# A change to a kernel

A Trainium2 kernel in raw Bass. Each change is traced through the code before it is run; then its result is given, and at the end why.

## The inputs

From the reference program:

~~~python
kernel_name = 'mk_vit_tower_d1_tok_img768_r4_9559c4'
~~~

The reference program's inputs, by name, type and shape:

~~~text
x: float32 [64, 4, 96, 96]
L0_tok_ln1_g: float32 [4096]
L0_tok_ln1_b: float32 [4096]
L0_tok_W_proj: float32 [4096, 192]
L0_tok_b_proj: float32 [192]
L0_tok_ln2_g: float32 [192]
L0_tok_ln2_b: float32 [192]
L0_attn_Wq: float32 [192, 384]
L0_attn_Wk: float32 [192, 384]
L0_attn_Wv: float32 [192, 192]
L0_attn_lambda_p: float32 [12, 1, 1]
L0_attn_Wo: float32 [192, 192]
L0_attn_bo: float32 [192]
L0_ffn_w_fc: float32 [768, 192]
L0_ffn_b_fc: float32 [768]
L0_ffn_w_proj: float32 [192, 768]
L0_ffn_b_proj: float32 [192]
L0_ffn_alpha_e: float32 [3]
L0_ffn_alpha_r: float32 [3]
~~~

## The kernel

This version passes the check below. Parts that the changes do not touch are left out, as marked.

~~~python
from contextlib import ExitStack
import concourse.bass as bass
from concourse import mybir
F32 = mybir.dt.float32
F32R = mybir.dt.float32r
ALU = mybir.AluOpType
ACT = mybir.ActivationFunctionType
AX_X = mybir.AxisListType.X
P = 128
PATCH = 32
CH = 4
D1 = CH * PATCH * PATCH
HID = 192
# ... lines 14 to 17 left out
def vit_block(nc, x, ln1_g, ln1_b, W_proj, b_proj, ln2_g, ln2_b, Wq, Wk, Wv, lambda_p, Wo, bo,
              w_fc, b_fc, w_out, b_out, alpha_e, alpha_r, out):
    B, _, IMG, _ = x.shape
    SIDE = IMG // PATCH
    NTOK = SIDE * SIDE
    BH = 32
    HALVES = B // BH
    TILES = HALVES * SIDE
    TT = SIDE * BH
    HEADS = lambda_p.shape[0]
    DH = HID // HEADS
    HQ = P // BH
    HPG = HEADS // HQ
    GW = HPG * DH
    G5 = 5
    KC = 16
    NK = D1 // P
    WC = 8
    NWC = NK // WC
    YW = 2 * HID + 2
    LO = HID + 2
    KH = HID // 2
    SSQ = 400
# ... lines 41 to 46 stand in the diff
            return ctx.enter_context(nc.sbuf_tensor(name, shape, dt))
        def sem(name):
# ... lines 49 to 68 stand in the diff
        st = sb("st", [TT, 32])
        t1 = sb("t1", [TT, HID])
        t2 = sb("t2", [TT, HID])
        h0 = sb("h0", [TT, TILES, HID])
# ... lines 73 to 79 stand in the diff
        sc = sb("sc", [P, 2, NTOK * NTOK * HPG])
        pr = sb("pr", [P, 2, NTOK * NTOK * HPG])
        mx = sb("mx", [P, 2 * NTOK, HPG])
        lam = sb("lam", [P, 2, HPG])
        oc = sb("oc", [P, NTOK, GW])
        hT2 = sb("hT2", [KH, 2, HT])
        w0T = sb("w0T", [KH, 2, FF])
        w1T = sb("w1T", [P, MT, HID])
        brow = sb("brow", [MT, P])
        b0 = sb("b0", [P, MT])
        al = sb("al", [P, 6])
# ... lines 91 to 97 stand in the diff
        ps = ctx.enter_context(nc.psum_tensor("ps", [P, 8, 512], F32))
        Y = [ps[:, 0, :], ps[:, 1, :]]
        QK = [ps[:, 2, :], ps[:, 3, :]]
        TR = ps[:, 4, :]
        WOB = [ps[:, 5, :], ps[:, 7, :]]
        PB, PSM = ps[:, 7, :], ps[:, 6, :]
        PREP = [ps[:, 0, :], ps[:, 1, :], ps[:, 6, :], ps[:, 7, :]]
        OTB = [ps[:, 0, :], ps[:, 1, :], ps[:, 6, :]]
        rows_in, w_in = sem("rows_in"), [sem(f"w_in{c}") for c in range(NWC)]
        x_in = [sem(f"x_in{i}") for i in range(2)]
        bc_in, wqkv_in, wo_in, ffn_in = sem("bc_in"), sem("wqkv_in"), sem("wo_in"), sem("ffn_in")
        small_in = sem("small_in")
        at_in = [sem(f"at_in{i}") for i in range(HALVES)]
        out_done = sem("out_done")
        zeroed, ident_ok, sel_ok, ones_ok, msk_ok = (sem("zeroed"), sem("ident_ok"), sem("sel_ok"),
                                                     sem("ones_ok"), sem("msk_ok"))
        rows_ok = sem("rows_ok")
        rowsT_ok, gb_ok, betaW_ok = sem("rowsT_ok"), sem("gb_ok"), sem("betaW_ok")
        wg_ok, wh_ok, wl_ok = sem("wg_ok"), sem("wh_ok"), sem("wl_ok")
        xT_ok, xh_ok, xl_ok, sq_ok = sem("xT_ok"), sem("xh_ok"), sem("xl_ok"), sem("sq_ok")
        chunk_done, y_ok, y_read = sem("chunk_done"), sem("y_ok"), sem("y_read")
        var_ok, std_ok = sem("var_ok"), sem("std_ok")
        hn_ok, tr_ok, hT_ok, qkv_ps_ok, qkv_ok = (sem("hn_ok"), sem("tr_ok"), sem("hT_ok"),
                                                  sem("qkv_ps_ok"), sem("qkv_ok"))
        sc_ok, exp_ok, oc_ok, oT_ps_ok, oT_ok = (sem("sc_ok"), sem("exp_ok"), sem("oc_ok"),
                                                 sem("oT_ps_ok"), sem("oT_ok"))
        wo_ps_ok, h1_ok = sem("wo_ps_ok"), sem("h1_ok")
        hn2_ok, tr2_ok, hT2_ok = sem("hn2_ok"), sem("tr2_ok"), sem("hT2_ok")
        fc_ok, gelu_ok, pj_ok, res_ok = sem("fc_ok"), sem("gelu_ok"), sem("pj_ok"), sem("res_ok")
        prep_ps, prep_sb, wsc_ok, w1_ok, b0_ok = (sem("prep_ps"), sem("prep_sb"), sem("wsc_ok"),
# ... lines 128 to 134 stand in the diff
            for c in cs:
                eng.dma_start(xn[c * BH:(c + 1) * BH, t % 2, :],
                              x[half * BH:(half + 1) * BH, c, hrow * PATCH:(hrow + 1) * PATCH, :]
                              .rearrange("b p v -> b (p v)")).then_inc(x_in[t % 2], 16)
        def load_w(eng, k, cs):
            wv = W_proj.rearrange("(p q c) n -> c q p n", q=PATCH, c=CH)
# ... lines 141 to 146 stand in the diff
            sp.dma_start(rows[:, 1, :], ln1_b.rearrange("(p k) -> p k", k=P)).then_inc(rows_in, 16)
            load_w(sp, 0, (0, 1))
            load_x(sp, 0, (0, 1))
            for k in range(1, NWC):
# ... lines 151 to 162 stand in the diff
                sp.dma_start(lam[g * BH:(g + 1) * BH, 0, :],
# ... lines 164 to 175 stand in the diff
                    sp.wait_ge(sq_ok, SIDE * (t + 1))
                    load_x(sp, t + 2, range(CH))
                if t + 2 == TILES:
                    sp.wait_ge(xT_ok, 2 * (t + 1))
                    sp.wait_ge(sq_ok, SIDE * (t + 1))
                    sp.dma_start(wfc, w_fc.rearrange("(t p) e -> p t e", p=P)).then_inc(ffn_in, 16)
                    sp.dma_start(wpj, w_out.rearrange("(k e) h -> e k h", k=2)).then_inc(ffn_in, 16)
                if t >= 1:
                    send_heads(t - 1)
            send_heads(TILES - 1)
            for t in range(TILES):
                sp.wait_ge(res_ok, t + 1)
                half, hrow = t // SIDE, t % SIDE
                for w in range(SIDE):
                    sp.dma_start(out[half * BH:(half + 1) * BH, hrow * SIDE + w, :],
                                 h0[w * BH:(w + 1) * BH, t, :]).then_inc(out_done, 16)
            sp.wait_ge(out_done, 16 * SIDE * TILES)
        @block.gpsimd
        def _(pool):
            pool.memset(ident[:, :], 0.0).then_inc(zeroed, 1)
            pool.wait_ge(zeroed, 1)
            pool.affine_select(out=ident[:, :], in_=ident[:, :], compare_op=ALU.not_equal, fill=1.0, base=0,
                               pattern=[[-1, P]], channel_multiplier=1).then_inc(ident_ok, 1)
            pool.memset(msk[:, :, :, :], 1.0).then_inc(zeroed, 1)
            pool.wait_ge(zeroed, 2)
            for i, e in enumerate(EMBED):
# ... lines 202 to 222 stand in the diff
            for k, e1 in enumerate(EMBED):
                v = wfc[:, :, e0:e1]
# ... lines 225 to 230 stand in the diff
                v = w1T[:, :, e0:e1]
# ... lines 232 to 244 stand in the diff
            def sqrt_():
                lns[0] += 1
                act.wait_ge(var_ok, lns[0])
                act.activation(st[:, 17:18], st[:, 16:17], ACT.Sqrt).then_inc(std_ok, 1)
            def split_high(t, kc):
                c = 2 * t + kc
# ... lines 251 to 257 stand in the diff
                for w in range(SIDE):
                    if SIDE * t + w:
                        act.wait_ge(sq_ok, SIDE * t + w)
                    act.activation(squares.rearrange("p (r q) -> p r q", q=PATCH), v[:, w], ACT.Square,
                                   accum_out=ssq[:, SIDE * t + w:SIDE * t + w + 1]).then_inc(sq_ok, 1)
            def hT_copy(t):
                act.wait_ge(tr_ok, t + 1)
                act.activation(hT[:, :, :].rearrange("p k t -> p (k t)"), TR[0:KH, 0:2 * TT],
                               ACT.Copy).then_inc(hT_ok, 1)
# ... lines 267 to 288 stand in the diff
            square(1)
            for t in range(TILES):
                for _ in range(3):
                    sqrt_()
                if t >= 1:
                    qkv_copy(t - 1)
                if t + 2 < TILES:
                    split_high(t + 2, 0)
                hT_copy(t)
                if t + 2 < TILES:
                    split_high(t + 2, 1)
                    square(t + 2)
                if t == TILES - 1:
                    qkv_copy(t)
            for i in range(8):
                act.wait_ge(prep_ps, i + 1)
                src = PREP[i % 4]
                if i < 4:
                    a, n = (0, 4 * P) if i % 2 == 0 else (4 * P, 2 * P)
                    act.activation(w0T[:, i // 2, a:a + n], src[0:KH, 0:n], ACT.Copy).then_inc(prep_sb, 1)
                elif i < 7:
                    a = 2 * (i - 4)
                    act.activation(w1T[:, a:a + 2, :].rearrange("p t e -> p (t e)"), src[:, 0:2 * HID],
                                   ACT.Copy).then_inc(prep_sb, 1)
                else:
                    act.activation(b0[:, :], src[:, 0:MT], ACT.Copy).then_inc(prep_sb, 1)
            act.wait_ge(small_in, 16 * 7)
            act.activation(lam[:, 1, :], lam[:, 0, :], ACT.Exp).then_inc(lam_ok, 1)
            def exp_(half):
                act.wait_ge(sc_ok, half + 1)
                act.activation(pr[:, :, :].rearrange("p a b -> p (a b)"), sc[:, :, :].rearrange("p a b -> p (a b)"),
                               ACT.Exp, scale=SCALE).then_inc(exp_ok, 1)
            def post(half):
# ... lines 322 to 330 stand in the diff
                    act.activation(hT2[:, :, i * TT:(i + 1) * TT],
                                   TR[0:KH, 0:2 * TT].rearrange("p (k t) -> p k t", k=2),
                                   ACT.Copy).then_inc(hT2_ok, 1)
                act.wait_ge(b0_ok, 1)
                for m in range(MT):
                    act.wait_ge(fc_ok, MT * half + m + 1)
                    if half:
                        act.wait_ge(pj_ok, SIDE)
                    act.activation(gT[:, m, :], QK[m % 2][:, 0:HT], ACT.Gelu_apprx_tanh,
# ... lines 340 to 345 left out
        def _(dve):
            n = [0]
            def step(ins):
                n[0] += 1
                ins.then_inc(dve_step, 1)
                dve.wait_ge(dve_step, n[0])
            lns = [0]
            def rstd():
# ... lines 354 to 362 stand in the diff
                    w = KC * TT
                    dve.transpose(xT[:, kc, :], xn[:, t % 2, kc * w:(kc + 1) * w]).then_inc(xT_ok, 1)
            def row_norm(src):
                step(dve.bn_stats(st[:, 0:6], src))
                step(dve.bn_aggr(st[:, 6:8], st[:, 0:6]))
                dve.tensor_scalar(st[:, 16:17], st[:, 7:8], EPS, None, ALU.add).then_inc(var_ok, 1)
                rstd()
            def embed_norm(t):
# ... lines 371 to 380 stand in the diff
                                         in1=st[:, 9:10], op0=ALU.mult, op1=ALU.subtract).then_inc(var_ok, 1)
                step(dve.scalar_tensor_tensor(out=t1[:, :], in0=colsum[:, :], scalar=st[:, 8:9],
                                              in1=y[0:TT, 0:HID], op0=ALU.mult, op1=ALU.add))
                dve.tensor_tensor(t2[:, :], t1[:, :], y[0:TT, LO:YW], ALU.add).then_inc(y_read, 1)
                rstd()
                dve.wait_ge(y_read, t + 1)
                step(dve.scalar_tensor_tensor(out=t1[:, :], in0=t2[:, :], scalar=st[:, 18:19], in1=bias1[:, :],
                                              op0=ALU.mult, op1=ALU.add))
                row_norm(t1[:, :])
                step(dve.tensor_scalar(t2[:, :], t1[:, :], st[:, 6:7], st[:, 18:19], ALU.subtract, ALU.mult))
                step(dve.tensor_tensor(t1[:, :], t2[:, :], bc[:, 1, :], ALU.mult))
                step(dve.tensor_tensor(h0[:, t, :], t1[:, :], bc[:, 2, :], ALU.add))
                row_norm(h0[:, t, :])
                if t >= 2:
                    dve.wait_ge(tr_ok, t - 1)
# ... lines 396 to 411 stand in the diff
                s = by_row(sc[:, :, :])
                step(dve.tensor_reduce(mx[:, :, :], s.rearrange("p a m h -> p a h m"), AX_X, ALU.max))
                dve.tensor_tensor(s, s, mx[:, :, :].unsqueeze(2).to_broadcast([P, 2 * NTOK, NTOK, HPG]),
                                  ALU.subtract).then_inc(sc_ok, 1)
            def softmax_mix(half):
                e = by_row(pr[:, :, :])
                dve.wait_ge(exp_ok, half + 1)
                step(dve.tensor_reduce(mx[:, :, :], e.rearrange("p a m h -> p a h m"), AX_X, ALU.add))
                step(dve.reciprocal(mx[:, :, :], mx[:, :, :]))
                dve.wait_ge(lam_ok, 1)
                r1 = mx[:, NTOK:2 * NTOK, :]
                step(dve.tensor_tensor(r1, r1, lam[:, 1, :].unsqueeze(1).to_broadcast([P, NTOK, HPG]), ALU.mult))
# ... lines 424 to 441 stand in the diff
                dve.wait_ge(bo_ok, t + 1)
                dve.tensor_tensor(h0[:, t, :], h0[:, t, :], WOB[t % 2][0:TT, 0:HID], ALU.add).then_inc(h1_ok, 1)
                dve.wait_ge(h1_ok, t + 1)
                row_norm(h0[:, t, :])
                if t >= 2:
                    dve.wait_ge(tr2_ok, t - 1)
                dve.tensor_scalar(hn[:, t % 2, :], h0[:, t, :], st[:, 6:7], st[:, 18:19], ALU.subtract,
                                  ALU.mult).then_inc(hn2_ok, 1)
                dve.wait_ge(hn2_ok, t + 1)
            def ffn_residual(t):
                dve.wait_ge(pj_ok, t + 1)
                dve.wait_ge(fbadd_ok, t + 1)
                dve.tensor_tensor(h0[:, t, :], h0[:, t, :], WOB[t % 2][0:TT, 0:HID], ALU.add).then_inc(res_ok, 1)
# ... lines 455 to 475 stand in the diff
            dve.wait_ge(msk_ok, 9)
            for j in range(3):
                step(dve.tensor_scalar(msk[:, :, j, :], msk[:, :, j, :], al[:, 3 + j:4 + j], None, ALU.mult))
            step(dve.tensor_tensor(cf[:, :, :], msk[:, :, 0, :], msk[:, :, 1, :], ALU.add))
            step(dve.tensor_tensor(cf[:, :, :], cf[:, :, :], msk[:, :, 2, :], ALU.add))
            for i in range(3):
                step(dve.tensor_scalar(cf[:, i, :], cf[:, i, :], al[:, i:i + 1], None, ALU.mult))
            step(dve.tensor_tensor(cf[:, 1, :], cf[:, 1, :], cf[:, 2, :], ALU.add))
            dve.tensor_tensor(cf[:, 0, :], cf[:, 0, :], cf[:, 1, :], ALU.add).then_inc(cf_ok, 1)
            step(dve.tensor_reduce(cb[:, 0:1], al[:, 3:6], AX_X, ALU.add))
            step(dve.tensor_scalar(al[:, 0:3], al[:, 0:3], cb[:, 0:1], None, ALU.mult))
            step(dve.tensor_tensor(al[:, 1:2], al[:, 1:2], al[:, 2:3], ALU.add))
            step(dve.tensor_tensor(al[:, 0:1], al[:, 0:1], al[:, 1:2], ALU.add))
            e0 = 0
            for k, e1 in enumerate(EMBED):
                dve.tensor_scalar(bc[:, 4, e0:e1], bc[:, 4, e0:e1], al[0:TT, k:k + 1], None,
                                  ALU.mult).then_inc(fb_ok, 1)
                e0 = e1
            turn(2)
            embed_norm(1)
# ... lines 496 to 527 stand in the diff
                ffn_residual(t)
        @block.tensor
        def _(pe):
            pe.wait_ge(ident_ok, 1)
            pe.wait_ge(rows_ok, 1)
            for i in range(2):
                last = pe.transpose(TR[:, i * NK:(i + 1) * NK], rows2[:, i, :], ident[0:NK, 0:NK])
            last.then_inc(rowsT_ok, 1)
            pe.wait_ge(gb_ok, 1)
            for k in range(NK):
                if k % WC == 0:
                    pe.wait_ge(w_in[k // WC], 64)
                last = pe.matmul(PB[0:TT, 0:HID], gb[:, 1, k:k + 1].to_broadcast([P, TT]), wraw[:, k, :],
                                 start=(k == 0), stop=(k == NK - 1))
                if k % WC == WC - 1:
                    last.then_inc(betaW_ok, 1)
            def project(t, upto):
                y = Y[t % 2]
                for k in range(*upto):
                    c = 2 * t + k // KC
                    if k % KC == 0:
                        pe.wait_ge(xl_ok, c + 1)
# ... lines 550 to 564 stand in the diff
                pe.wait_ge(sq_ok, SIDE * (t + 1))
                pe.wait_ge(sel_ok, 1)
                for w in range(SIDE):
                    last = pe.matmul(Y[t % 2][w * BH:(w + 1) * BH, SSQ:SSQ + 1], sel[:, :],
                                     ssq[:, SIDE * t + w:SIDE * t + w + 1], start=True, stop=True)
                last.then_inc(y_ok, 1)
            def turn_rows(t):
                pe.wait_ge(hn_ok, t + 1)
                if t:
                    pe.wait_ge(hT_ok, t)
                for k in range(2):
                    last = pe.transpose(TR[0:KH, k * TT:(k + 1) * TT], hn[:, t % 2, k * KH:(k + 1) * KH],
                                        ident[0:TT, 0:TT])
                last.then_inc(tr_ok, 1)
            def heads(t):
                pe.wait_ge(hT_ok, t + 1)
                if t == 0:
                    pe.wait_ge(wqkv_in, 16 * 6)
                else:
                    pe.wait_ge(qkv_ok, t)
# ... lines 585 to 598 stand in the diff
                heads(t - 1)
            turn_rows(TILES - 1)
            heads(TILES - 1)
            pe.wait_ge(y_read, TILES)
            for i in range(8):
# ... lines 604 to 606 left out
                if i < 4:
# ... lines 608 to 610 left out
                    for j, m in enumerate(ts):
                        last = pe.transpose(dst[0:KH, j * P:(j + 1) * P],
                                            wfc[:, m, (i // 2) * KH:(i // 2 + 1) * KH], ident[:, :])
                elif i < 7:
                    for j in range(2):
                        m = 2 * (i - 4) + j
                        for k in range(2):
                            a = j * HID + k * KH
                            last = pe.transpose(dst[:, a:a + KH], wpj[:, k, m * P:(m + 1) * P], ident[0:KH, 0:KH])
                else:
                    pe.wait_ge(small_in, 16 * 7)
                    last = pe.transpose(dst[:, 0:MT], brow[:, :], ident[0:MT, 0:MT])
                last.then_inc(prep_ps, 1)
            def post(half):
                pe.wait_ge(oc_ok, half + 1)
                pe.wait_ge(prep_sb, 8)
                for i in range(3):
# ... lines 628 to 646 stand in the diff
                    pe.wait_ge(hn2_ok, t + 1)
                    if t:
                        pe.wait_ge(hT2_ok, t)
                    else:
                        pe.wait_ge(hT_ok, TILES)
                    for k in range(2):
                        last = pe.transpose(TR[0:KH, k * TT:(k + 1) * TT], hn[:, t % 2, k * KH:(k + 1) * KH],
                                            ident[0:TT, 0:TT])
                    last.then_inc(tr2_ok, 1)
                pe.wait_ge(hT2_ok, SIDE * (half + 1))
                for m in range(MT):
                    if m >= 2:
                        pe.wait_ge(gelu_ok, MT * half + m - 1)
                    elif half:
                        pe.wait_ge(gelu_ok, MT)
                    else:
                        pe.wait_ge(qkv_ok, TILES)
                    for k in range(2):
                        last = pe.matmul(QK[m % 2][:, 0:HT], w0T[:, k, m * P:(m + 1) * P], hT2[:, k, :],
                                         start=(k == 0), stop=(k == 1))
                    last.then_inc(fc_ok, 1)
                pe.wait_ge(gelu_ok, MT * (half + 1))
                pe.wait_ge(w1_ok, 3)
                for i in range(SIDE):
                    t = SIDE * half + i
                    pe.wait_ge(h1_ok, min(SIDE * (half + 1), t + 3))
                    if i >= 2:
                        pe.wait_ge(res_ok, t - 1)
                    for m in range(MT):
                        last = pe.matmul(WOB[t % 2][0:TT, 0:HID], gT[:, m, i * TT:(i + 1) * TT], w1T[:, m, :],
                                         start=(m == 0), stop=(m == MT - 1))
                    last.then_inc(pj_ok, 1)
# ... lines 679 to 684 left out
def kernel(**inputs):
# ... lines 686 to 691 left out
    for name in _INS:
        a = _np.ascontiguousarray(inputs[name])
        arrays[f"in_{name}_dram"] = a
        args.append(nc.dram_tensor(f"in_{name}_dram", a.shape, _mybir.dt.from_np(a.dtype), kind="ExternalInput").ap())
    for i, (shape, dtype) in enumerate(_OUTS):
        dt = _mybir.dt.from_np(_np.dtype(dtype))
        args.append(nc.dram_tensor(f"out_{i}_dram", shape, dt, kind="ExternalOutput").ap())
# ... lines 699 to 702 left out
~~~

## The check

Each version is built for the chip and then run in the instruction-level simulator with its race detector on. The run must end, and the outputs must be finite and agree with the reference within bounds. A version can fail by a data race, a semaphore race, a deadlock, NaN or inf, wrong values, a read of memory that it has not written, or a refusal by the build. The simulator fills memory that was never written with NaN and refuses most reads of bytes that still belong to an earlier tile.

## Change 1, to the kernel above

~~~diff
--- before.py
+++ after.py
@@ -41,6 +41,9 @@
     MT = FF // P
     HT = SIDE * TT
     SCALE = float(DH) ** -0.5
+    XW = TT + 2
+    PIECE = SIDE * NTOK * GW
+    PIECES = [[(0, 3, 0, 3)], [(3, 3, 0, 6), (0, 3, 3, 3)], [(6, 3, 0, 9), (0, 6, 6, 3)]]
     ctx = ExitStack()
     with ctx:
         def sb(name, shape, dt=F32):
@@ -49,20 +52,19 @@
             return ctx.enter_context(nc.semaphore(name))
         xn = sb("xn", [P, 2, PATCH * IMG])
         xT = sb("xT", [P, 2, KC * TT])
-        xh = sb("xh", [P, 2, KC * TT], F32R)
-        xl = sb("xl", [P, 2, KC * TT], F32R)
+        xh = sb("xh", [P, 2, KC, XW], F32R)
+        xl = sb("xl", [P, 2, KC, XW], F32R)
         wraw = sb("wraw", [P, NK, HID])
         whl = sb("whl", [P, NK, YW], F32R)
-        scratch = sb("scratch", [P, NTOK * P])
-        squares = scratch[:, 0:PATCH * PATCH]
-        oT = scratch[0:GW, :].rearrange("p (g n b) -> p g n b", g=HQ, n=NTOK)
+        squares = sb("squares", [P, PATCH * PATCH])
+        oT = squares[:, 0:2 * NTOK * BH].rearrange("p (k n b) -> p k n b", k=2, n=NTOK)
         ssq = sb("ssq", [P, TILES * SIDE])
         rows = sb("rows", [NK, 2, P])
         rows2 = sb("rows2", [NK, 2, P])
         gb = sb("gb", [P, 2, NK])
         ident = sb("ident", [P, P])
         sel = sb("sel", [P, BH])
-        ones = sb("ones", [P, TT], F32R)
+        ones = sb("ones", [P, TT])
         colsum = sb("colsum", [TT, HID])
         bias1 = sb("bias1", [TT, HID])
         bc = sb("bc", [TT, 5, HID])
@@ -73,7 +75,7 @@
         hn = sb("hn", [TT, 2, HID])
         hT = sb("hT", [KH, 2, TT])
         wqkv = sb("wqkv", [KH, 2, G5 * HID])
-        wo = sb("wo", [GW, HQ, HID])
+        wo = sb("wo", [P, 2, HID])
         qkv = sb("qkv", [TT, HQ * G5 * GW])
         at = [sb(f"at{i}", [P, NTOK, G5 * GW]) for i in range(HALVES)]
         vc = sb("vc", [P, NTOK, GW])
@@ -91,7 +93,10 @@
         msk = sb("msk", [P, 3, 3, MT])
         cf = sb("cf", [P, 3, MT])
         cb = sb("cb", [P, 3])
-        prod = wraw[:, :, :].rearrange("p a b -> p (a b)")[:, 0:NTOK * NTOK * GW]
+        flat = wraw[:, :, :].rearrange("p a b -> p (a b)")
+        prod = flat[:, 0:PIECE]
+        pprod = [flat[:, (1 + i) * PIECE:(2 + i) * PIECE] for i in range(2)]
+        csrow = flat[TT:TT + 1, 3 * PIECE:3 * PIECE + HID]
         wfc = xn[:, 0, 0:MT * HID].rearrange("p (t e) -> p t e", t=MT)
         wpj = xn[0:KH, 0, MT * HID:MT * HID + 2 * FF].rearrange("p (k h) -> p k h", k=2)
         gT = xn[:, 1, 0:MT * HT].rearrange("p (m t) -> p m t", m=MT)
@@ -128,7 +133,11 @@
                                                   sem("w1_ok"), sem("b0_ok"))
         lam_ok, cf_ok, fb_ok, bo_ok, fbadd_ok = (sem("lam_ok"), sem("cf_ok"), sem("fb_ok"),
                                                  sem("bo_ok"), sem("fbadd_ok"))
+        wlp_ok, x1s_ok, cs_ok, csb_ok, zero_ok = (sem("wlp_ok"), sem("x1s_ok"), sem("cs_ok"), sem("csb_ok"),
+                                                  sem("zero_ok"))
+        pprod_ok, pprod_used, mix_ok, heads_out = sem("pprod_ok"), sem("pprod_used"), sem("mix_ok"), sem("heads_out")
         dve_step, act_step, pool_step = sem("dve_step"), sem("act_step"), sem("pool_step")
+        heads_dram = nc.dram_tensor("heads_dram", (HALVES, HQ, BH, NTOK, G5 * GW), F32, kind="Internal").ap()
         block = ctx.enter_context(nc.Block())
         def load_x(eng, t, cs):
             half, hrow = t // SIDE, t % SIDE
@@ -141,6 +150,15 @@
             for c in cs:
                 eng.dma_start(wraw[c * PATCH:(c + 1) * PATCH, k * WC:(k + 1) * WC, :],
                               wv[c, :, k * WC:(k + 1) * WC, :]).then_inc(w_in[k], 16)
+        def qk(half, m, n0, nn, m0, mm):
+            a, shape = at[half], [P, nn, mm, GW]
+            return (a[:, n0:n0 + nn, m * GW:(m + 1) * GW].unsqueeze(2).to_broadcast(shape),
+                    a[:, m0:m0 + mm, (2 + m) * GW:(3 + m) * GW].unsqueeze(1).to_broadcast(shape))
+        def pv(half, i):
+            shape = [P, SIDE, NTOK * HPG, DH]
+            return (pr[:, 0, :].rearrange("p (n a) -> p n a", n=NTOK)[:, SIDE * i:SIDE * (i + 1)].unsqueeze(3)
+                    .to_broadcast(shape),
+                    vc[:, :, :].rearrange("p m (h d) -> p (m h) d", d=DH).unsqueeze(1).to_broadcast(shape))
         @block.sync
         def _(sp):
             sp.dma_start(rows[:, 0, :], ln1_g.rearrange("(p k) -> p k", k=P)).then_inc(rows_in, 16)
@@ -151,12 +169,14 @@
                 load_w(sp, k, (0, 1))
             load_x(sp, 1, (0, 1, 2, 3))
             for i, v in enumerate((b_proj, ln2_g, ln2_b, bo, b_out)):
-                sp.dma_start(bc[:, i, :], v.rearrange("(a n) -> a n", a=1).partition_broadcast(TT)
-                             if False else v.partition_broadcast(TT)).then_inc(bc_in, 16)
+                sp.dma_start(bc[:, i, :], v.partition_broadcast(TT)).then_inc(bc_in, 16)
             for kt in range(2):
                 for w, a, n in ((Wq, 0, 2 * HID), (Wk, 2 * HID, 2 * HID), (Wv, 4 * HID, HID)):
                     sp.dma_start(wqkv[:, kt, a:a + n], w[kt * KH:(kt + 1) * KH, :]).then_inc(wqkv_in, 16)
-            sp.dma_start(wo[:, :, :], Wo.rearrange("(g e) n -> e g n", g=HQ)).then_inc(wo_in, 16)
+            sp.wait_ge(zero_ok, 1)
+            for g in range(HQ):
+                a = 64 * (g % 2)
+                sp.dma_start(wo[a:a + GW, g // 2, :], Wo[g * GW:(g + 1) * GW, :]).then_inc(wo_in, 16)
             sp.dma_start(al[:, 0:3], alpha_e.partition_broadcast(P)).then_inc(small_in, 16)
             sp.dma_start(al[:, 3:6], alpha_r.partition_broadcast(P)).then_inc(small_in, 16)
             for g in range(HQ):
@@ -164,12 +184,16 @@
                              lambda_p[g * HPG:(g + 1) * HPG, 0, 0].partition_broadcast(BH)).then_inc(small_in, 16)
             sp.dma_start(brow[:, :], b_fc.rearrange("(t p) -> t p", p=P)).then_inc(small_in, 16)
             def send_heads(t):
+                half, n0 = t // SIDE, (t % SIDE) * SIDE
                 sp.wait_ge(qkv_ok, t + 1)
                 for w in range(SIDE):
-                    for g in range(HQ):
-                        sp.dma_start(at[t // SIDE][g * BH:(g + 1) * BH, (t % SIDE) * SIDE + w, :],
-                                     qkv[w * BH:(w + 1) * BH, g * G5 * GW:(g + 1) * G5 * GW])\
-                            .then_inc(at_in[t // SIDE], 16)
+                    sp.dma_start(heads_dram[half, :, :, n0 + w, :].rearrange("g b e -> b g e"),
+                                 qkv[w * BH:(w + 1) * BH, :].rearrange("b (g e) -> b g e", g=HQ))\
+                        .then_inc(heads_out, 16)
+                sp.wait_ge(heads_out, 16 * SIDE * (t + 1))
+                sp.dma_start(at[half][:, n0:n0 + SIDE, :],
+                             heads_dram[half, :, :, n0:n0 + SIDE, :].rearrange("g b n e -> (g b) n e"))\
+                    .then_inc(at_in[half], 16)
             for t in range(TILES):
                 if t + 2 < TILES:
                     sp.wait_ge(xT_ok, 2 * (t + 1))
@@ -202,21 +226,41 @@
                 for j, r in enumerate(RATIO):
                     pool.affine_select(out=msk[:, i, j, :], in_=msk[:, i, j, :], compare_op=ALU.is_gt, fill=0.0,
                                        base=r * e, pattern=[[-P, MT]], channel_multiplier=-1).then_inc(msk_ok, 1)
-            for k in range(NWC):
+            def low_w(k):
                 pool.wait_ge(wh_ok, k + 1)
                 s = slice(k * WC, (k + 1) * WC)
                 pool.tensor_tensor(whl[:, s, LO:YW], wraw[:, s, :], whl[:, s, 0:HID].bitcast(F32),
-                                   ALU.subtract).then_inc(wl_ok, 1)
-            for t in range(TILES):
-                for kc in range(2):
-                    pool.wait_ge(xh_ok, 2 * t + kc + 1)
-                    pool.tensor_tensor(xl[:, kc, :], xT[:, kc, :], xh[:, kc, :].bitcast(F32),
-                                       ALU.subtract).then_inc(xl_ok, 1)
-            n = [0]
-            def step(ins):
-                n[0] += 1
-                ins.then_inc(pool_step, 1)
-                pool.wait_ge(pool_step, n[0])
+                                   ALU.subtract).then_inc(wlp_ok, 1)
+            def low_x(t, kc):
+                pool.wait_ge(xh_ok, 2 * t + kc + 1)
+                pool.tensor_tensor(xl[:, kc, :, 0:TT], xT[:, kc, :].rearrange("p (k t) -> p k t", t=TT),
+                                   xh[:, kc, :, 0:TT].bitcast(F32), ALU.subtract).then_inc(xl_ok, 1)
+            items = [0]
+            def item(out, in0, in1):
+                i = items[0]
+                items[0] += 1
+                if i >= 2:
+                    pool.wait_ge(pprod_used, i - 1)
+                pool.tensor_tensor(out(pprod[i % 2]), in0, in1, ALU.mult).then_inc(pprod_ok, 1)
+            def scores(t):
+                half = t // SIDE
+                pool.wait_ge(at_in[half], 16 * (t % SIDE + 1))
+                for n0, nn, m0, mm in PIECES[t % SIDE]:
+                    item(lambda b: b[:, 0:nn * mm * GW].rearrange("p (n m e) -> p n m e", n=nn, m=mm),
+                         *qk(half, 1, n0, nn, m0, mm))
+            def values(half):
+                pool.wait_ge(mix_ok, half + 1)
+                item(lambda b: b.rearrange("p (n a d) -> p n a d", n=SIDE, d=DH), *pv(half, 1))
+            low_w(1)
+            low_x(0, 0)
+            low_w(3)
+            low_x(0, 1)
+            low_x(1, 0)
+            low_x(1, 1)
+            for t in range(2, TILES):
+                low_x(t, 0)
+                low_x(t, 1)
+                scores(t - 2)
             pool.wait_ge(cf_ok, 1)
             pool.wait_ge(ffn_in, 32)
             e0 = 0
@@ -225,6 +269,20 @@
                 pool.tensor_tensor(v, v, cf[:, k, :].unsqueeze(2).to_broadcast([P, MT, e1 - e0]),
                                    ALU.mult).then_inc(wsc_ok, 1)
                 e0 = e1
+            def residual_bo(t):
+                pool.wait_ge(hn_ok, t + 1)
+                pool.tensor_tensor(h0[:, t, :], h0[:, t, :], bc[:, 3, :], ALU.add).then_inc(bo_ok, 1)
+            def residual_fb(t):
+                pool.wait_ge(fb_ok, 3)
+                pool.wait_ge(hn2_ok, t + 1)
+                pool.tensor_tensor(h0[:, t, :], h0[:, t, :], bc[:, 4, :], ALU.add).then_inc(fbadd_ok, 1)
+            for t in range(SIDE):
+                residual_bo(t)
+            values(0)
+            scores(4)
+            for t in range(SIDE, TILES):
+                residual_bo(t)
+            scores(5)
             pool.wait_ge(prep_sb, 7)
             e0 = 0
             for k, e1 in enumerate(EMBED):
@@ -232,13 +290,11 @@
                 pool.tensor_tensor(v, v, cf[:, k, :].unsqueeze(2).to_broadcast([P, MT, e1 - e0]),
                                    ALU.mult).then_inc(w1_ok, 1)
                 e0 = e1
-            for t in range(TILES):
-                pool.wait_ge(hn_ok, t + 1)
-                pool.tensor_tensor(h0[:, t, :], h0[:, t, :], bc[:, 3, :], ALU.add).then_inc(bo_ok, 1)
-            pool.wait_ge(fb_ok, 3)
-            for t in range(TILES):
-                pool.wait_ge(hn2_ok, t + 1)
-                pool.tensor_tensor(h0[:, t, :], h0[:, t, :], bc[:, 4, :], ALU.add).then_inc(fbadd_ok, 1)
+            for t in range(SIDE):
+                residual_fb(t)
+            values(1)
+            for t in range(SIDE, TILES):
+                residual_fb(t)
         @block.scalar
         def _(act):
             lns = [0]
@@ -251,7 +307,8 @@
                 act.wait_ge(xT_ok, c + 1)
                 if c >= 2:
                     act.wait_ge(chunk_done, c - 1)
-                act.activation(xh[:, kc, :], xT[:, kc, :], ACT.Copy).then_inc(xh_ok, 1)
+                act.activation(xh[:, kc, :, 0:TT], xT[:, kc, :].rearrange("p (k t) -> p k t", t=TT),
+                               ACT.Copy).then_inc(xh_ok, 1)
             def square(t):
                 act.wait_ge(x_in[t % 2], 64 * (t // 2 + 1))
                 v = xn[:, t % 2, :].rearrange("p (r w q) -> p w r q", w=SIDE, q=PATCH)
@@ -267,22 +324,26 @@
             def qkv_copy(t):
                 act.wait_ge(qkv_ps_ok, t + 1)
                 if t:
-                    act.wait_ge(at_in[(t - 1) // SIDE], 16 * SIDE * HQ * ((t - 1) % SIDE + 1))
+                    act.wait_ge(heads_out, 16 * SIDE * t)
                 w = 2 * G5 * GW
                 act.activation(qkv[:, 0:w], QK[0][0:TT, 0:w], ACT.Copy).then_inc(act_step, 1)
                 act.activation(qkv[:, w:2 * w], QK[1][0:TT, 0:w], ACT.Copy).then_inc(qkv_ok, 1)
+            def high_w(k):
+                act.wait_ge(wg_ok, k + 1)
+                s = slice(k * WC, (k + 1) * WC)
+                act.activation(whl[:, s, 0:HID], wraw[:, s, :], ACT.Copy).then_inc(wh_ok, 1)
             load_w(act, 0, (2, 3))
             load_x(act, 0, (2, 3))
             for k in range(1, NWC):
                 load_w(act, k, (2, 3))
-            act.wait_ge(wg_ok, 1)
-            for k in range(NWC):
-                act.wait_ge(wg_ok, k + 1)
-                s = slice(k * WC, (k + 1) * WC)
-                act.activation(whl[:, s, 0:HID], wraw[:, s, :], ACT.Copy).then_inc(wh_ok, 1)
-                if k == 0:
-                    split_high(0, 0)
-                    split_high(0, 1)
+            act.wait_ge(zero_ok, 2)
+            act.activation(st[0:1, 20:21], st[0:1, 21:22], ACT.Sqrt).then_inc(act_step, 1)
+            high_w(0)
+            split_high(0, 0)
+            high_w(1)
+            high_w(2)
+            split_high(0, 1)
+            high_w(3)
             square(0)
             split_high(1, 0)
             split_high(1, 1)
@@ -322,9 +383,10 @@
                 for i in range(3):
                     act.wait_ge(oT_ps_ok, 3 * half + i + 1)
                     n = min(4, NTOK - 4 * i)
-                    act.activation(oT[:, :, 4 * i:4 * i + n, :].rearrange("p g n b -> p n g b"),
-                                   OTB[i][0:GW, 0:n * P].rearrange("p (n g b) -> p n g b", g=HQ, b=BH),
-                                   ACT.Copy).then_inc(oT_ok, 1)
+                    src = OTB[i][0:GW, 0:n * P].rearrange("p (n k g b) -> p g k n b", k=2, g=2, b=BH)
+                    for g in range(2):
+                        act.activation(oT[64 * g:64 * g + GW, :, 4 * i:4 * i + n, :], src[:, g],
+                                       ACT.Copy).then_inc(oT_ok, 1)
                 for i in range(SIDE):
                     sqrt_()
                     act.wait_ge(tr2_ok, SIDE * half + i + 1)
@@ -354,9 +416,9 @@
                 lns[0] += 1
                 dve.wait_ge(std_ok, lns[0])
                 step(dve.reciprocal(st[:, 18:19], st[:, 17:18]))
-            def turn(t):
+            def turn(t, *kcs):
                 dve.wait_ge(x_in[t % 2], 64 * (t // 2 + 1))
-                for kc in range(2):
+                for kc in kcs or (0, 1):
                     c = 2 * t + kc
                     if c >= 2:
                         dve.wait_ge(xl_ok, c - 1)
@@ -371,10 +433,12 @@
                 y = Y[t % 2]
                 dve.wait_ge(y_ok, t + 1)
                 if t == 0:
-                    step(dve.tensor_copy(t1[:, :], PSM[0:TT, LO:YW]))
+                    step(dve.tensor_copy(csrow, y[TT:TT + 1, 0:HID]))
+                    dve.tensor_tensor(csrow, csrow, y[TT:TT + 1, LO:YW], ALU.add).then_inc(cs_ok, 1)
                     dve.wait_ge(bc_in, 16 * 5)
-                    dve.tensor_tensor(colsum[:, :], t1[:, :], PSM[0:TT, 0:HID], ALU.add)
-                    step(dve.tensor_tensor(bias1[:, :], bc[:, 0, :], PB[0:TT, 0:HID], ALU.add))
+                    dve.tensor_tensor(bias1[:, :], bc[:, 0, :], PB[0:TT, 0:HID], ALU.add)
+                    dve.wait_ge(csb_ok, 1)
+                    step(dve.tensor_copy(colsum[:, :], PSM[0:TT, 0:HID]))
                 step(dve.tensor_scalar(st[:, 8:9], y[0:TT, HID:HID + 1], -1.0 / D1, None, ALU.mult))
                 step(dve.tensor_scalar(st[:, 9:10], st[:, 8:9], st[:, 8:9], EPS, ALU.mult, ALU.subtract))
                 dve.scalar_tensor_tensor(out=st[:, 16:17], in0=y[0:TT, SSQ:SSQ + 1], scalar=1.0 / D1,
@@ -396,16 +460,28 @@
                 dve.tensor_scalar(hn[:, t % 2, :], h0[:, t, :], st[:, 6:7], st[:, 18:19], ALU.subtract,
                                   ALU.mult).then_inc(hn_ok, 1)
                 dve.wait_ge(hn_ok, t + 1)
-            def scores(half, m):
-                a = at[half]
-                if m == 0:
-                    dve.wait_ge(at_in[half], 16 * SIDE * HQ * SIDE)
-                v = prod.rearrange("p (n m e) -> p n m e", n=NTOK, m=NTOK)
-                q = a[:, :, m * GW:(m + 1) * GW].unsqueeze(2).to_broadcast([P, NTOK, NTOK, GW])
-                k = a[:, :, (2 + m) * GW:(3 + m) * GW].unsqueeze(1).to_broadcast([P, NTOK, NTOK, GW])
-                step(dve.tensor_tensor(v, q, k, ALU.mult))
-            def sum_d(m):
-                step(dve.tensor_reduce(sc[:, m, :], prod.rearrange("p (a d) -> p a d", d=DH), AX_X, ALU.add))
+            used = [0]
+            def sum_items(out, view):
+                used[0] += 1
+                dve.wait_ge(pprod_ok, used[0])
+                dve.tensor_reduce(out, view(pprod[(used[0] - 1) % 2]), AX_X, ALU.add).then_inc(pprod_used, 1)
+                dve.wait_ge(pprod_used, used[0])
+            def scores(t):
+                half = t // SIDE
+                dve.wait_ge(at_in[half], 16 * (t % SIDE + 1))
+                if half:
+                    dve.wait_ge(exp_ok, half)
+                for n0, nn, m0, mm in PIECES[t % SIDE]:
+                    def view(b):
+                        return b[:, 0:nn * mm * GW].rearrange("p (n a d) -> p n a d", n=nn, d=DH)
+                    def out(m):
+                        return sc[:, m, :].rearrange("p (n a) -> p n a", n=NTOK)[:, n0:n0 + nn,
+                                                                                m0 * HPG:(m0 + mm) * HPG]
+                    q, k = qk(half, 0, n0, nn, m0, mm)
+                    step(dve.tensor_tensor(prod[:, 0:nn * mm * GW].rearrange("p (n m e) -> p n m e", n=nn, m=mm),
+                                           q, k, ALU.mult))
+                    step(dve.tensor_reduce(out(0), view(prod), AX_X, ALU.add))
+                    sum_items(out(1), view)
             def by_row(v):
                 return v.rearrange("p a (n m h) -> p (a n) m h", n=NTOK, m=NTOK)
             def softmax_max(half):
@@ -424,18 +500,21 @@
                 step(dve.tensor_tensor(e, e, mx[:, :, :].unsqueeze(2).to_broadcast([P, 2 * NTOK, NTOK, HPG]),
                                        ALU.mult))
                 step(dve.tensor_copy(vc[:, :, :], at[half][:, :, 4 * GW:5 * GW]))
-                step(dve.tensor_tensor(pr[:, 0, :], pr[:, 0, :], pr[:, 1, :], ALU.subtract))
+                dve.tensor_tensor(pr[:, 0, :], pr[:, 0, :], pr[:, 1, :], ALU.subtract).then_inc(mix_ok, 1)
+                dve.wait_ge(mix_ok, half + 1)
             def values(half):
-                pw = pr[:, 0, :].rearrange("p (n a) -> p n a", n=NTOK).unsqueeze(3)\
-                    .to_broadcast([P, NTOK, NTOK * HPG, DH])
-                vv = vc[:, :, :].rearrange("p m (h d) -> p (m h) d", d=DH).unsqueeze(1)\
-                    .to_broadcast([P, NTOK, NTOK * HPG, DH])
-                step(dve.tensor_tensor(prod.rearrange("p (n a d) -> p n a d", n=NTOK, d=DH), pw, vv, ALU.mult))
-            def sum_m(half):
                 if half:
                     dve.wait_ge(oT_ps_ok, 3)
-                dve.tensor_reduce(oc[:, :, :], prod.rearrange("p (n m e) -> p n e m", n=NTOK, m=NTOK), AX_X,
-                                  ALU.add).then_inc(oc_ok, 1)
+                def view(b):
+                    return b.rearrange("p (n m e) -> p n e m", n=SIDE, m=NTOK)
+                def products(i):
+                    w, v = pv(half, i)
+                    step(dve.tensor_tensor(prod.rearrange("p (n a d) -> p n a d", n=SIDE, d=DH), w, v, ALU.mult))
+                products(0)
+                step(dve.tensor_reduce(oc[:, 0:SIDE, :], view(prod), AX_X, ALU.add))
+                products(2)
+                sum_items(oc[:, SIDE:2 * SIDE, :], view)
+                dve.tensor_reduce(oc[:, 2 * SIDE:NTOK, :], view(prod), AX_X, ALU.add).then_inc(oc_ok, 1)
                 dve.wait_ge(oc_ok, half + 1)
             def attn_residual_norm(t):
                 dve.wait_ge(wo_ps_ok, t + 1)
@@ -455,21 +534,36 @@
             dve.wait_ge(ident_ok, 1)
             dve.tensor_reduce(sel[:, :], ident[:, :].rearrange("p (c b) -> p b c", b=BH), AX_X,
                               ALU.add).then_inc(sel_ok, 1)
-            dve.memset(ones[:, :].bitcast(F32), 1.0).then_inc(ones_ok, 1)
+            dve.memset(wo[:, :, :], 0.0).then_inc(zero_ok, 1)
+            dve.memset(st[:, :], 1.0).then_inc(zero_ok, 1)
+            dve.memset(ones[:, :], 1.0).then_inc(ones_ok, 1)
             dve.memset(whl[:, :, HID:LO].bitcast(F32), 1.0).then_inc(ones_ok, 1)
+            dve.memset(xh[:, :, :, TT:XW].bitcast(F32), 1.0).then_inc(ones_ok, 1)
+            dve.memset(xl[:, :, :, TT:XW].bitcast(F32), 0.0).then_inc(ones_ok, 1)
             dve.wait_ge(rows_in, 32)
             dve.tensor_copy(rows2[:, :, :].rearrange("p i (c q) -> p i q c", c=CH),
                             rows[:, :, :].rearrange("p i (q c) -> p i q c", c=CH)).then_inc(rows_ok, 1)
             dve.wait_ge(rowsT_ok, 1)
             dve.tensor_copy(gb[:, :, :].rearrange("p a b -> p (a b)"), TR[:, 0:2 * NK]).then_inc(gb_ok, 1)
             dve.wait_ge(gb_ok, 1)
-            for k in range(NWC):
+            def gamma_w(k):
                 dve.wait_ge(betaW_ok, k + 1)
                 s = slice(k * WC, (k + 1) * WC)
                 dve.tensor_tensor(wraw[:, s, :], wraw[:, s, :],
                                   gb[:, 0, s].unsqueeze(2).to_broadcast([P, WC, HID]), ALU.mult).then_inc(wg_ok, 1)
-                if k == 0:
-                    turn(0)
+            def low_w(k):
+                dve.wait_ge(wh_ok, k + 1)
+                s = slice(k * WC, (k + 1) * WC)
+                dve.tensor_tensor(whl[:, s, LO:YW], wraw[:, s, :], whl[:, s, 0:HID].bitcast(F32),
+                                  ALU.subtract).then_inc(wl_ok, 1)
+            gamma_w(0)
+            turn(0, 0)
+            gamma_w(1)
+            low_w(0)
+            gamma_w(2)
+            turn(0, 1)
+            gamma_w(3)
+            low_w(2)
             turn(1)
             embed_norm(0)
             dve.wait_ge(small_in, 16 * 7)
@@ -496,32 +590,28 @@
             turn(3)
             embed_norm(2)
             turn(4)
+            scores(0)
             embed_norm(3)
             turn(5)
-            scores(0, 0)
-            sum_d(0)
+            scores(1)
             embed_norm(4)
-            scores(0, 1)
+            scores(2)
+            softmax_max(0)
             embed_norm(5)
-            sum_d(1)
-            softmax_max(0)
+            scores(3)
+            softmax_mix(0)
+            values(0)
+            scores(4)
             dve.wait_ge(prep_sb, 8)
             dve.tensor_tensor(b0[:, :], b0[:, :], cf[:, 0, :], ALU.mult).then_inc(b0_ok, 1)
-            softmax_mix(0)
-            values(0)
-            sum_m(0)
-            scores(1, 0)
-            sum_d(0)
+            scores(5)
+            softmax_max(1)
             for t in range(SIDE):
                 attn_residual_norm(t)
-            scores(1, 1)
-            sum_d(1)
-            softmax_max(1)
+            softmax_mix(1)
+            values(1)
             for t in range(SIDE):
                 ffn_residual(t)
-            softmax_mix(1)
-            values(1)
-            sum_m(1)
             for t in range(SIDE, TILES):
                 attn_residual_norm(t)
             for t in range(SIDE, TILES):
@@ -550,15 +640,13 @@
                     if k == 0 and t >= 2:
                         pe.wait_ge(y_read, t - 1)
                     if t == 0 and k % WC == 0:
-                        pe.wait_ge(wl_ok, k // WC + 1)
+                        pe.wait_ge((wl_ok, wlp_ok)[k // WC % 2], k // WC // 2 + 1)
                     if t == 0 and k == 0:
-                        pe.wait_ge(ones_ok, 2)
-                    if t == 0:
-                        pe.matmul(PSM[0:TT, 0:YW], ones[:, :], whl[:, k, :], start=(k == 0), stop=(k == NK - 1))
-                    s = slice((k % KC) * TT, (k % KC + 1) * TT)
-                    pe.matmul(y[0:TT, 0:YW], xh[:, k // KC, s], whl[:, k, :], start=(k == 0), stop=False)
-                    last = pe.matmul(y[0:TT, 0:LO], xl[:, k // KC, s], whl[:, k, 0:LO], start=False,
-                                     stop=(k == NK - 1))
+                        pe.wait_ge(ones_ok, 4)
+                    pe.matmul(y[0:TT + 1, 0:YW], xh[:, k // KC, k % KC, 0:TT + 1], whl[:, k, :], start=(k == 0),
+                              stop=False)
+                    last = pe.matmul(y[0:TT + 1, 0:LO], xl[:, k // KC, k % KC, 0:TT + 1], whl[:, k, 0:LO],
+                                     start=False, stop=(k == NK - 1))
                     if k % KC == KC - 1:
                         last.then_inc(chunk_done, 1)
             def sum_squares(t):
@@ -585,14 +673,17 @@
                 w = wqkv[:, :, :].rearrange("p k (g h e) -> p k h g e", g=G5, h=HQ)
                 for b in range(2):
                     for k in range(2):
-                        last = pe.matmul(QK[b][0:TT, 0:2 * G5 * GW].rearrange("p (h g e) -> p h g e", h=2, g=G5)
-                                         if False else QK[b][0:TT, 0:2 * G5 * GW],
+                        last = pe.matmul(QK[b][0:TT, 0:2 * G5 * GW],
                                          hT[:, k, :], w[:, k, 2 * b:2 * b + 2], start=(k == 0), stop=(k == 1))
                 last.then_inc(qkv_ps_ok, 1)
             project(0, (0, NK))
             sum_squares(0)
             for t in range(1, TILES):
-                project(t, (0, 3 * NK // 4))
+                if t == 1:
+                    project(t, (0, NK // 4))
+                    pe.wait_ge(cs_ok, 1)
+                    pe.matmul(PSM[0:TT, 0:HID], ones[TT:TT + 1, :], csrow, start=True, stop=True).then_inc(csb_ok, 1)
+                project(t, (NK // 4 if t == 1 else 0, 3 * NK // 4))
                 turn_rows(t - 1)
                 project(t, (3 * NK // 4, NK))
                 sum_squares(t)
@@ -628,19 +719,18 @@
                     for j in range(min(4, NTOK - 4 * i)):
                         last = pe.transpose(OTB[i][0:GW, j * P:(j + 1) * P], oc[:, 4 * i + j, :], ident[:, :])
                     last.then_inc(oT_ps_ok, 1)
-                pe.wait_ge(wo_in, 16)
+                pe.wait_ge(wo_in, 16 * HQ)
                 for i in range(SIDE):
                     t = SIDE * half + i
-                    pe.wait_ge(oT_ok, 3 * half + (3 * i + 2) // 4 + 1)
+                    pe.wait_ge(oT_ok, 6 * half + 2 * ((3 * i + 2) // 4 + 1))
                     if i >= 2:
                         pe.wait_ge(h1_ok, t - 1)
                     if half and i < 2:
                         pe.wait_ge(res_ok, SIDE)
-                    for g in range(HQ):
+                    for k in range(2):
                         last = pe.matmul(WOB[t % 2][0:TT, 0:HID],
-                                         oT[:, g, SIDE * i:SIDE * (i + 1), :].rearrange("p n b -> p (n b)"),
-                                         wo[:, g, :],
-                                         start=(g == 0), stop=(g == HQ - 1))
+                                         oT[:, k, SIDE * i:SIDE * (i + 1), :].rearrange("p n b -> p (n b)"),
+                                         wo[:, k, :], start=(k == 0), stop=(k == 1))
                     last.then_inc(wo_ps_ok, 1)
                 for i in range(SIDE):
                     t = SIDE * half + i
~~~

### Trace

1. Hunks in order.
 - Constants XW, PIECE, PIECES are added.
 - xh/xl are padded, oT moves into `squares`, and ones becomes F32.
 - wo becomes [P,2,HID].
 - prod, pprod and csrow are views of wraw.
 - New semaphores and `heads_dram` appear, with helpers `qk` and `pv`.
 - SP: wo arrives in four DMAs behind zero_ok, and `send_heads` goes through DRAM with one at_in DMA per tile.
 - Pool: low_w(1), low_w(3), score and value items, residual order.
 - ACT: `high_w` order, a Sqrt warm-up, six oT copies per half.
 - DVE: `turn(t, *kcs)`, colsum through row 96, piecewise scores and values, reordered tail.
 - PE: 97-row projection, a broadcast matmul into bank 6, two-step WOB.

2. Sizes. The tile loops fit SIDE=3, NTOK=9, TT=96, TILES=6, HALVES=2, NK=32, HQ=4 and GW=48. PIECE = 3*9*48 = 1296. `csrow` covers 3888..4080 of wraw's 6144 columns, past prod and both pprod buffers. Growth of xh/xl is small, and wo and scratch shrink, so no space sum is needed.

3. Startup counts. ones_ok gets four DVE increments and PE waits 4. zero_ok gets wo, then st, and the waits are 1 and 2. The projection waits at k=0,8,16,24 are wl_ok 1, wlp_ok 1, wl_ok 2, wlp_ok 2, which match DVE low_w(0), Pool low_w(1), DVE low_w(2), Pool low_w(3). `turn(0, 0)` passes the tuple (0,), which is truthy, so it does one chunk.

4. Can the startup order block? ACT split_high(0,0) needs xT_ok 1, from turn(0,0) after gamma_w(0). ACT high_w(1) needs gamma_w(1), which DVE does without ACT. DVE low_w(2) needs wh_ok 3, and ACT's high_w(2) needs only wg_ok 3. Pool low_w(3) needs wh_ok 4 after split_high(0,1), whose turn(0,1) stands before gamma_w(3). The chain ends.

5. Row 96. Column 96 of xh is 1.0 and of xl is 0.0, both memset before ones_ok 4. Row 96 of y is therefore the column sum of the high part at 0:192 and of the low part at 194:386. DVE copies one, adds the other (one PSUM input), and increments cs_ok. PE multiplies `ones[TT:TT + 1, :]` by csrow into bank 6, and both operands are F32 on partition 96. DVE waits csb_ok before reading bank 6. csrow's old bytes belong to wraw k=20..21, last read by DVE low_w(2) behind wh_ok 3, and y_ok lies behind all of that. Values agree with the old colsum.

6. Does oT read unwritten rows 48..63 and 112..127? `squares` was written across all 128 partitions by ACT. Those rows are finite, and the matching wo rows are zero by the memset that the DMAs wait for. The group mapping `(n k g b)` agrees with `a = 64 * (g % 2)`, `g // 2`. oT_ok counts are 2 per i, and PE waits 6*half + 2*(...). This closes.

7. Score pieces. t%3=0 covers n0..2, m0..2. t%3=1 adds n3..5 with m0..5 and n0..2 with m3..5. t%3=2 adds n6..8 with m0..8 and n0..5 with m6..8. All 81 pairs occur once, and the largest piece is 27*48=1296.

8. Item order. Pool issues scores 0..3 as items 0; 1,2; 3,4; 5, then values(0)=6, scores(4)=7,8, scores(5)=9,10, values(1)=11. DVE sums in the same order. Item 2 waits pprod_used 1, from DVE scores(0) after turn(4), which needs xl_ok 8, and Pool low_x(3,*) stands before scores(1). turn(5) needs xl_ok 10, and Pool reaches low_x(4,*) after item 2. No cycle follows. The left-out ACT tail holds the exact place of exp_(1) and is not guessed at.

9. DRAM hop. Three writes raise heads_out by 48, and SP waits 48*(t+1) before the read back. ACT's reuse of qkv waits `heads_out, 16 * SIDE * t`, and writes for tile t need the later qkv_ok t+1, so this semaphore has no mixed increments.

10. at_in. Each tile now issues one DMA with `.then_inc(at_in[half], 16)`, and DVE and Pool wait `16 * (t % SIDE + 1)`: 16, 32, 48. Can the wait for 16 be met by increments of tile 1's DMA? SP never waits at_in. The removed ACT wait on at_in for tile t-1 was what kept the previous delivery complete before the next qkv copy, and heads_out now covers only the DRAM writes.

11. Is there another order? The tile 1 delivery needs qkv_ok 2, from qkv_copy(1) in ACT's t=2 trip. That copy follows the three Sqrts of embed_norm(2). It also needs heads(1) on PE. DVE reaches scores(0), the first at_in wait, only after embed_norm(2), turn(3), embedded tail and turn(4), so nothing before qkv_ok 2 depends on at_in[0] ≥ 16. SP's t=2 trip asks xT_ok 6 and sq_ok 9, and heads_out 96, none of them implying at_in.

12. Correction to step 11: in the call list turn(3) stands before embed_norm(2), and turn(4) and scores(0) after it. The conclusion stands, for scores(0) is still after the Sqrts that release qkv_copy(1).

13. So the deliveries of tiles 0 and 1 can be in flight together on at_in[0]. The Trainium skill's page "DMA: Bandwidth & Descriptors" says that completion is not FIFO per issuing engine and that two in-flight DMAs sharing a semaphore can fill each other's count. The waits for 16 in Pool `scores(0)` and DVE `scores(0)` can be met by mixed increments.

14. Next trips. Tile 2's delivery needs qkv_copy(2), behind embed_norm(3), while DVE's wait for 32 stands later, in scores(1) after turn(5). The same overlap occurs there. In half 1, tiles 3 to 5 are delivered as soon as qkv is ready, while scores(3) waits 16 after embed_norm(5), so the overlap is wider still. Only the wait for 48 is a full total.

15. Reuse. sc for half 1 waits exp_ok 1. exp_(1) rewrites pr only after sc_ok 2, and DVE has by then consumed Pool's values(0) product. h0's Pool additions keep the hn_ok/bo_ok and hn2_ok/fbadd_ok pairs. These close.

16. Weighing. Arithmetic, counts and slot order close. The intermediate at_in waits have no ordering against the next delivery on the same semaphore, on every schedule of this program, and the first is met at scores(0). The forecast is a semaphore race. The remaining doubt is whether same-queue DMAs are treated as ordered by the detector.

Verdict before the run: it fails with a semaphore race (chance of passing: 27 in 100).

### Result

The version passed the check.

## Why change 1 passed

A near version failed with a data race:

~~~text
RaceCondition: Single-core race (core 0)
READ(sc) without proper synchronization with prior op WRITE(sc) which is DVE instruction #181, but this READ is only synchronized with DVE instructions through #179.
Prior Instruction I-937 : DVE TensorReduce wait:S[dve_step]>=111 out=[dt.float32@sc_set:[[486, 128], [27, 3], [1, 9]]] in=[dt.float32@wraw_set:[[6144, 128], [16, 27], [1, 16]]] op=AluOpType.add axis=AxisListType.X  update:S[dve_step]++1
Current Instruction I-482 : ACT Activation wait:S[sc_ok]>=1 out=[dt.float32@pr_set:[[486, 128], [1, 486]]] in=[dt.float32@sc_set:[[486, 128], [1, 486]], 0, 0.25, 0] func=ActivationFunctionType.Exp  update:S[exp_ok]++1
~~~

From that version to this one (the hunks that bear on the fault; 5 others are left out):

~~~diff
--- before.py
+++ after.py
@@ -471,4 +470,6 @@
                 half = t // SIDE
                 dve.wait_ge(at_in[half], 16 * (t % SIDE + 1))
+                if half:
+                    dve.wait_ge(exp_ok, half)
                 for n0, nn, m0, mm in PIECES[t % SIDE]:
                     def view(b):
~~~

The riskiest place is `scores(3)`, which DVE issues right after `embed_norm(5)`. `sc` has a single copy for both halves, and ACT's half 0 `Exp` reads all of it. In the kernel before the change, `scores(1, 0)` came after `softmax_mix(0)`, whose `dve.wait_ge(exp_ok, half + 1)` protected `sc`. The change moves `scores(3)` ahead of `softmax_mix(0)`, so the new `if half: dve.wait_ge(exp_ok, half)` has to do it.

The near version lacks those two lines. Its message pairs the `Exp` waiting `sc_ok` >= 1 with a DVE reduce that writes 3 rows of 9 at step 27. That is the first piece, `(0, 3, 0, 3)`, and in half 1 it is `scores(3)`. The read is ordered with DVE only through #179, and the reduce is #181. The rule, from the message and the code, is that a rewrite must wait for the other engine's read.

The wait closes no cycle. `exp_(0)` follows ACT's eight prep copies, and PE's prep needs `y_read` 6, which `embed_norm(5)` gives before `scores(3)`. `sc_ok` 1 is given earlier, in `softmax_max(0)`.

On a chip. No chip run of this version is shown, and a pass in the simulator leaves that open.

The trace in hindsight. The forecast was wrong. Steps 10, 11, 13, 14 and 16 go astray: step 11 lists "heads_out 96, none of them implying at_in". The page "DMA: Bandwidth & Descriptors" says that a semaphore increment is a strongly ordered write, landing after every earlier write from that SDMA engine, across its queues. SP issues tile 0's delivery, then tile 1's three DRAM writes, then `sp.wait_ge(heads_out, 16 * SIDE * (t + 1))`, then tile 1's delivery. The slowest dimensions are 32 for the writes and 128 for the delivery, so by that page's rule both likely use all 16 engines. A `heads_out` of 96 then implies that delivery 0 has landed, and `at_in` is not mixed. The trace cited the page's warning but not this sentence. How the checker itself orders these DMAs is not shown.

Step 15 did name the wait that matters, "sc for half 1 waits exp_ok 1". It neither quoted it nor noted that `scores(3)` now precedes `softmax_mix(0)`, nor tested the wait for a cycle.

To carry over. When a single-buffered producer is moved ahead of the step whose wait covered it, find the new wait for the other engine's read and check that it closes no cycle. Before calling a shared DMA semaphore mixed, check whether a full wait on later DMAs over the same engines already implies that the earlier one landed.
